# A change to a kernel

A Trainium2 kernel in raw Bass. Each change is traced through the code before it is run; then its result is given, and at the end why.

## The inputs

The reference program's inputs, by name, type and shape:

~~~text
L0_attn_a_x: float32 [4, 1024, 256]
L0_attn_a_W_dq: float32 [128, 256]
L0_attn_a_W_uq: float32 [256, 128]
L0_attn_a_W_dkv: float32 [128, 256]
L0_attn_a_W_uk: float32 [256, 128]
L0_attn_a_W_uv: float32 [256, 128]
L0_attn_a_W_o: float32 [256, 256]
L0_attn_b_conv_w: float32 [256, 4]
L0_attn_b_Wq: float32 [256, 128]
L0_attn_b_Wk: float32 [256, 128]
L0_attn_b_Wv: float32 [256, 256]
L0_attn_b_Wb: float32 [256, 4]
L0_attn_b_Wg: float32 [256, 256]
L0_attn_b_norm_w: float32 [64]
L0_attn_b_Wo: float32 [256, 256]
L0_ffn_wf: float32 [256, 256]
L0_ffn_uf: float32 [256, 256]
L0_ffn_bf: float32 [256]
L0_ffn_wi: float32 [256, 256]
L0_ffn_ui: float32 [256, 256]
L0_ffn_bi: float32 [256]
L0_ffn_wc: float32 [256, 256]
L0_ffn_uc: float32 [256, 256]
L0_ffn_bc: float32 [256]
L0_ffn_wo: float32 [256, 256]
L0_ffn_uo: float32 [256, 256]
L0_ffn_bo: float32 [256]
L0_ffn_in_c: float32 [256]
~~~

## The kernel

This version passes the check below. Parts that the changes do not touch are left out, as marked.

~~~python
from contextlib import ExitStack
import numpy as np
import concourse.bass as bass
from concourse import mybir
F32 = mybir.dt.float32
BF16 = mybir.dt.bfloat16
F32R = mybir.dt.float32r
ALU = mybir.AluOpType
ACT = mybir.ActivationFunctionType
AXIS_X = mybir.AxisListType.X
P = 128
B, T, C = 4, 1024, 256
TOKENS = B * T
TILES = TOKENS // P
KT = C // P
BANK = 512
GROUPS = TOKENS // BANK
TPG = BANK // P
EPS = 1e-5
NH, HS = 16, 16
HPU = 4
UNITS_PER_B = NH // HPU
QB = T // P
QC = T // BANK
STACKS = 3
MASKED = -float(2.0 ** 100)
DH, DK, DV = 4, 32, 64
CH = 32
CHUNKS = T // CH
# ... lines 30 to 36 left out
    def did(self, *event):
        self.count += self.by
        self.value[event] = self.count
        return self.handle, self.by
# ... lines 41 to 45 left out
    def did(self, *event):
        return self.raised.did(self.stage, *event)
# ... lines 48 to 84 left out
class Kernel:
    def __init__(self, nc, ctx, io):
        self.nc, self.ctx, self.io = nc, ctx, io
        self.psum_pairs = [ctx.enter_context(nc.psum_tensor(f"psum{i}", [P, 2, BANK], F32)) for i in range(4)]
        self.bank = [pair[:, j, :] for pair in self.psum_pairs for j in range(2)]
        self.groups, self.shared = [], {}
        def sb(name, shape, dt=F32):
# ... lines 92 to 103 stand in the diff
        self.ffn_bo = sb("ffn_bo", [P, C])
        self.first_b = sb("ffn_first_biases", [P, 3, KT])
# ... lines 106 to 116 left out
    def shared_signals(self, kind, stage, engines):
        if kind not in self.shared:
            self.shared[kind] = self.stage_signals(kind, engines)
# ... lines 120 to 139 stand in the diff
        e.dma_start(self.ffn_bo[:, :], self.io["ffn_bo"].to_broadcast([P, C])).then_inc(*self.s["ffn_b_in"].did(1))
    def load_x_sync(self, e, groups):
# ... lines 142 to 159 left out
    def vector(self, e, unmet, i, part=slice(0, TPG)):
# ... lines 161 to 170 left out
        for _ in self.pieces(e, unmet, i):
# ... lines 172 to 196 left out
GUESTS, HIGH = 8, 3e38
class Attention:
    WEIGHTS = (("wdqT", [P, KT, P]), ("wdkvT", [P, KT, P]), ("wuqT", [P, C]), ("wuq", [P, KT, P]),
# ... lines 200 to 209 stand in the diff
        with ExitStack() as ctx:
            def sb(name, shape, dt=F32):
# ... lines 212 to 230 stand in the diff
            self.veff = sb("a_veff", [P, C])
            self.wuk_q = sb("a_wuk_q", [P, P])
        early, at = self.weights[1][:, :, :].rearrange("p h x -> p (h x)"), 0
        for name, shape in self.WEIGHTS[3:]:
            n = shape[-1] * (KT if len(shape) == 3 else 1)
# ... lines 236 to 261 stand in the diff
        late = {}
        for u in range(len(self.units)):
            late[min((u + 1) * per + 2, len(maxima)) - 1] = ("negmax", u)
# ... lines 265 to 275 left out
        first, second = project(0), project(1)
# ... lines 277 to 280 left out
        self.score_bank, self.score_free, at = {}, {}, 0
        for n, heads in enumerate(self.scored):
# ... lines 283 to 293 left out
        for n, (u, kb, qc) in enumerate(self.steps):
            self.during[n] += take(lead + -(-per * (n + 1) // len(self.unit_steps)))
            if kb == (qc + 1) * TPG - 1:
                self.during[n + 3].append(("out", u, qc))
        self.during[len(self.steps) - 10].append(("first",))
        s, self.bank, self.released, held, at = self.s, {}, {}, {}, 0
# ... lines 300 to 310 stand in the diff
                        self.score_free[n, i] = held.get(self.score_bank[n, i])
# ... lines 312 to 318 stand in the diff
            return self.k.s["first_bias"]()
# ... lines 320 to 340 stand in the diff
    def span(self, n):
        u, kb, qc = self.steps[n]
        q0 = max(qc * BANK, kb * P)
        return q0, (qc + 1) * BANK - q0
# ... lines 345 to 350 left out
    def sync(self, e, unmet):
        k, s, io = self.k, self.s, self.k.io
        def load(u, halves):
            b, g = self.units[u]
            st = u % STACKS
            cols = slice(halves[0] * BANK, (halves[-1] + 1) * BANK)
            mt = g * HPU * HS // P
# ... lines 358 to 384 stand in the diff
            if len(shape) == 3:
                e.dma_start(dst[:, :, :], src.rearrange("(a p) n -> p a n", p=P)).then_inc(*raised.did(name))
            else:
                e.dma_start(dst[:, :], src).then_inc(*raised.did(name))
        k.load_x_sync(e, range(2, GROUPS))
        for item in self.prologue:
# ... lines 391 to 403 left out
    def gpsimd(self, e, unmet):
        k, s = self.k, self.s
        def take(item):
            if item[0] == "norm":
                if len(item) == 2 or item[2].stop == TPG:
# ... lines 409 to 430 stand in the diff
        for n, items in enumerate(self.during):
            if n == len(self.during) - GUESTS:
                self.guests["gpsimd"](e, unmet, [self.ln.s["turned"](GROUPS - 1, KT - 1)])
            for item in items:
                take(item)
                if item[0] == "out":
# ... lines 437 to 441 left out
                    e.tensor_tensor(x, x, self.onorm[(2 * u + qc) % 2][:, :, :, :].rearrange("p i h d -> p i (h d)"), ALU.add
                                    ).then_inc(*s["joined"].did(u, qc))
# ... lines 444 to 477 stand in the diff
            if kind == "out":
                u, qc = a
# ... lines 480 to 525 left out
            if kind == "v":
# ... lines 527 to 529 left out
                for n in range(2):
# ... lines 531 to 552 stand in the diff
            q0, width = self.span(n)
            off, first, last = q0 - qc * BANK, kb == 0, kb == (qc + 1) * TPG - 1
# ... lines 555 to 563 left out
        for item in self.prologue:
            make(item)
        for n, items in enumerate(self.during):
            for mine, i in self.mixed(n):
                if mine:
                    make(items[i])
                else:
                    scores(n, i)
            if 0 < n <= len(self.steps):
# ... lines 573 to 586 stand in the diff
                return
# ... lines 588 to 605 left out
            if kind == "lat":
# ... lines 607 to 610 left out
                e.activation(self.lat[g % 2][:, n, :], out[:, :], ACT.Copy).then_inc(*s["lat_out"].did(g, n))
            if kind == "qk":
# ... lines 613 to 634 stand in the diff
                e.wait_ge(*w)
            e.activation(self.weights[n % 2][:, heads[0]:heads[-1] + 1, 0:width],
                         bank[self.score_bank[n, i]][:, 0:len(heads) * width].rearrange("p (h x) -> p h x", h=len(heads)),
                         ACT.Exp, scale=HS ** -0.5).then_inc(*s["exp"].did(n, i))
# ... lines 639 to 645 left out
        for item in self.prologue:
# ... lines 647 to 657 left out
    def vector(self, e, unmet):
        k, s, bank = self.k, self.s, self.k.bank
        def take(item):
            kind, a = item[0], item[1:]
            if kind == "first":
                for w in unmet(k.s["first_mm"]()):
                    e.wait_ge(*w)
                e.tensor_tensor(k.first_b[:, :, :], bank[self.bank[item]][:, 0:6].rearrange("p (g m) -> p g m", g=3),
                                k.ffn_b[:, 0:3, :], ALU.add).then_inc(*k.s["first_bias"].did())
            if kind == "norm":
                self.ln.vector(e, unmet, *a)
# ... lines 669 to 695 stand in the diff
                                    ALU.min).then_inc(*s["negmax"].did(u))
# ... lines 697 to 715 stand in the diff
                rows = bank[self.bank[item]][:, :].rearrange("p (i h d) -> p i h d", i=TPG, h=HPU)
# ... lines 717 to 719 left out
                e.reciprocal(rs[:, :, :], rows[:, :, :, HS]).then_inc(*s["rden"].did(u, qc))
                for w in unmet(s["rden"](u, qc), s["joined"]((c - 2) // 2, c % 2) if c >= 2 else None):
                    e.wait_ge(*w)
                e.tensor_tensor(ns[:, :, :, :], rows[:, :, :, 0:HS],
                                rs[:, :, :].rearrange("p i (h o) -> p i h o", o=1).to_broadcast([P, TPG, HPU, HS]), ALU.mult
                                ).then_inc(*s["att_o"].did(u, qc))
        for item in self.prologue:
            take(item)
# ... lines 728 to 734 stand in the diff
                self.guests["vector"](e, unmet)
# ... lines 736 to 738 left out
class Ffn:
    TERMS = tuple((w, v, kt) for kt in range(KT) for w, v in PRODUCTS_R)
    SIXES = [2, 3, 4, 5, 6, 7]
    ORDER = ((0, 0), (0, 1), (1, 0), (1, 1), (2, 0), (3, 0), (2, 1), (3, 1))
    SUMS = {(GROUPS - 2, 1): (0, 1), (GROUPS - 2, 2): (2,), (GROUPS - 1, 0): (3,)}
    JOINS = {(GROUPS - 2, 2): (0, 1), (GROUPS - 1, 0): (2,), (GROUPS - 1, 1): (3,)}
    def __init__(self, k, tag, x_ready, before, ahead, early=None):
        self.k, self.before, self.ahead, self.guests, self.early = k, before, ahead, {}, early
        with ExitStack() as ctx:
            def sb(name, shape, dt=F32):
                return ctx.enter_context(k.nc.sbuf_tensor(tag + name, shape, dt))
# ... lines 750 to 767 left out
        self.bank = {item: k.bank[self.SIXES[n % 6]] for n, item in enumerate(made)}
        self.released = {made[n]: self.frees(made[n - 6]) for n in range(6, len(made))}
# ... lines 770 to 778 left out
        kind, a = item[0], item[1:]
# ... lines 780 to 849 left out
        k, s, bank, w_hi_lo = self.k, self.s, self.k.bank, self.w_parts
# ... lines 851 to 906 left out
        k, s, bank = self.k, self.s, self.k.bank
# ... lines 908 to 942 left out
        k, s, bank = self.k, self.s, self.k.bank
# ... lines 944 to 1021 left out
    def vector_state_output(self, e, unmet, j, halves=range(2)):
        k, s = self.k, self.s
        for half in halves:
# ... lines 1025 to 1039 left out
    def vector_end(self, e, unmet, step):
        self.vector_output(e, unmet, step, 1)
        if step:
            self.vector_join(e, unmet, step - 1, 1)
        if step == B - 1:
# ... lines 1045 to 1051 stand in the diff
    def __init__(self, k, x_ready, opens, before, late):
        self.k, self.opens, self.before, self.late = k, opens, before, late
        NQ, QK, HV, TAPS = self.NQ, self.QK, self.HV, self.TAPS
        with ExitStack() as ctx:
            def sb(name, shape, dt=F32):
                return ctx.enter_context(k.nc.sbuf_tensor("d_" + name, shape, dt))
# ... lines 1058 to 1087 left out
            self.oT = sb("oT", [P, KT, B, TPG, CH])
# ... lines 1089 to 1098 left out
        self.guests = {}
# ... lines 1100 to 1102 left out
        G = QB - 1
        return [self.s["out_mm"](G, B - 1), self.s["oT"](G, TPG - 1), self.s["joined"](G, B - 1), self.s["o_norm"](G, TPG - 1)]
    def front_end(self):
        c, G = CHUNKS - 1, QB - 1
# ... lines 1107 to 1114 left out
        G, step = divmod(slot + 5, TPG)
# ... lines 1116 to 1118 left out
        G, step = divmod(slot - LAG_OUT, TPG)
# ... lines 1120 to 1129 left out
        s, io = self.s, self.k.io
        loads = ((self.conv[:, :, :], io["d_conv"]), (self.w_qkb[:, :, :], io["d_qkb"]), (self.w_vg[:, :, :], io["d_vg"]),
                 (self.w_o[:, :, :], io["d_wo"]), (self.norm_w[:, :], io["d_norm"]))
        for i, (dst, src) in enumerate(loads):
# ... lines 1134 to 1136 left out
        for slot in range(FIRST_SLOT, LAST_SLOT):
# ... lines 1138 to 1174 left out
    def ln_gpsimd(self, e, unmet, G):
        k, norm = self.k, self.norm
        tiles = slice(G, TILES, QB)
        for w in unmet(norm["moments"](G, B - 1)):
            e.wait_ge(*w)
        e.tensor_scalar(k.rstd[:, tiles], k.moments[:, tiles, 1], EPS, None, ALU.add).then_inc(*norm["eps"].did(G))
        e.tensor_scalar(k.negmean[:, tiles], k.moments[:, tiles, 0], -1.0, None, ALU.mult
                        ).then_inc(*norm["negmean"].did(G))
        for w in unmet(norm["eps"](G), k.s["powers"]()):
            e.wait_ge(*w)
        e.tensor_tensor(k.rstd[:, tiles], k.rstd[:, tiles], k.half_power[:, 0:B], ALU.pow).then_inc(*norm["rstd"].did(G))
        for w in unmet(norm["rstd"](G), norm["negmean"](G)):
            e.wait_ge(*w)
        e.tensor_tensor(k.negmean[:, tiles], k.negmean[:, tiles], k.rstd[:, tiles], ALU.mult).then_inc(*norm["shift"].did(G))
    def ln_scalar(self, e, unmet, G):
        k, s, norm = self.k, self.s, self.norm
        for b in range(B):
            t = b * QB + G
            for w in unmet(norm["shift"](G), *([norm["turned"](G - 2, KT - 1)] if G >= 2 else self.opens["slots"])):
                e.wait_ge(*w)
            e.activation(self.ln[G % 2][:, b, :], k.xr[:, t, :], ACT.Identity, bias=k.negmean[:, t:t + 1], scale=k.rstd[:, t:t + 1]
                         ).then_inc(*s["normed"].did(G, b))
    def gpsimd(self, e, unmet):
        k, s, norm, heads = self.k, self.s, self.norm, self.heads
# ... lines 1199 to 1204 stand in the diff
            if slot == LATE:
                for w in unmet(*self.late):
# ... lines 1207 to 1213 stand in the diff
                               *self.before):
                    e.wait_ge(*w)
# ... lines 1216 to 1255 left out
        k, s, bcast, heads = self.k, self.s, self.bcast, self.heads
        os_, first, last = self.oss[Go % 2], part[0], part[-1]
        span = slice(first, last + 1)
# ... lines 1259 to 1281 left out
        for slot in range(FIRST_SLOT, LAST_SLOT):
# ... lines 1283 to 1384 left out
    def scalar(self, e, unmet):
# ... lines 1386 to 1388 left out
        for slot in range(FIRST_SLOT, LAST_SLOT):
# ... lines 1390 to 1433 left out
            if self.chunk(c):
                for w in unmet(s["tx_mm"](c), s["au_mm"](c - 2) if c >= 2 else None):
# ... lines 1436 to 1442 stand in the diff
                    self.features_scalar(e, unmet, G, kt)
                    if not G:
# ... lines 1445 to 1458 stand in the diff
                for kt in range(KT):
                    e.activation(self.w_o[:, kt, :], self.w_o[:, kt, :], ACT.Copy, scale=self.norm_w[:, kt:kt + 1]
# ... lines 1461 to 1503 left out
    def vector(self, e, unmet):
        k, s, norm, bcast, heads = self.k, self.s, self.norm, self.bcast, self.heads
# ... lines 1506 to 1513 left out
        for slot in range(FIRST_SLOT, LAST_SLOT):
# ... lines 1515 to 1561 left out
            for kt in self.convolved(G, step):
                xs = self.xg[G % 2]
                a3 = self.acc[kt][:, :].rearrange("p (b t) -> p b t", b=B)
                for i in range(1, TAPS):
                    for w in unmet(s["conv"](G, kt, i - 1) if i > 1 else s["tap"](G, kt), s["pad"](G), s["w_in"](2)):
                        e.wait_ge(*w)
                    e.scalar_tensor_tensor(out=a3, in0=xs[:, kt, :, i:i + P], scalar=self.conv[:, kt, i:i + 1], in1=a3,
                                           op0=ALU.mult, op1=ALU.add).then_inc(*s["conv"].did(G, kt, i))
# ... lines 1570 to 1577 stand in the diff
            if self.chunk(c):
# ... lines 1579 to 1595 left out
            if Go is not None and ostep >= 2:
                for b in range(2 * ostep - 4, 2 * ostep - 2):
# ... lines 1598 to 1600 left out
                    e.tensor_tensor(x, x, k.bank[b % 2][:, 0:C], ALU.add).then_inc(*s["joined"].did(Go, b))
# ... lines 1602 to 1607 stand in the diff
def build(nc, io):
# ... lines 1609 to 1611 left out
        first = Ffn(k, "f1_", attention.updated, attention.ends(), (0, 1))
# ... lines 1613 to 1657 left out
def constants():
    row, col = np.arange(P)[:, None], np.arange(P)[None, :]
# ... lines 1660 to 1666 stand in the diff
    ], axis=1)
def halves(w):
    return np.ascontiguousarray(w.reshape(KT, P, -1).transpose(1, 0, 2))
def lay_out(i):
    a = {n: np.asarray(v) for n, v in i.items()}
    A, D, F = "L0_attn_a_", "L0_attn_b_", "L0_ffn_"
    arrays = {
# ... lines 1674 to 1684 left out
        "d_norm": np.tile(a[D + "norm_w"], DH).reshape(KT, P).T,
    }
    return {n: np.ascontiguousarray(v) for n, v in arrays.items()}
# ... lines 1688 to 1694 stand in the diff
def kernel(**inputs):
# ... lines 1696 to 1699 left out
    io = declare(nc, arrays)
# ... lines 1701 to 1703 left out
~~~

## The check

Each version is built for the chip and then run in the instruction-level simulator with its race detector on. The run must end, and the outputs must be finite and agree with the reference within bounds. A version can fail by a data race, a semaphore race, a deadlock, NaN or inf, wrong values, a read of memory that it has not written, or a refusal by the build. The simulator fills memory that was never written with NaN and refuses most reads of bytes that still belong to an earlier tile.

## Change 1, to the kernel above

~~~diff
--- before.py
+++ after.py
@@ -92,12 +92,10 @@
             return ctx.enter_context(nc.sbuf_tensor(name, shape, dt))
         self.xr = sb("residual", [P, TILES, C])
         self.ident = sb("identity", [P, P])
-        self.mask_scores = sb("mask_scores", [P, P])
         self.masks = sb("masks_incl_strict", [P, 2, CH])
         self.eye32 = sb("identity_blocks", [P, CH])
         self.ident16 = sb("identity16", [P, P], BF16)
-        self.later16 = sb("mask_scores16", [P, BANK], BF16)
-        self.mask16 = self.later16[:, BANK - P:BANK]
+        self.masks16 = sb("mask_scores16", [P, 2, 2, P], BF16)
         self.half_power = sb("minus_half", [P, 2 * DH * TPG])
         self.ffn_w = sb("ffn_weights", [P, 8, KT, C])
         self.ffn_b = sb("ffn_biases", [P, 4, KT])
@@ -120,20 +118,19 @@
         return Shared(self.shared[kind], stage)
     def constants_scalar(self, e):
         at = 0
-        for buf in (self.ident[:, :], self.mask_scores[:, :], self.masks[:, 1, :], self.masks[:, 0, :], self.eye32[:, :]):
+        for buf in (self.ident[:, :], self.mask_scores, self.masks[:, 1, :], self.masks[:, 0, :], self.eye32[:, :]):
             n = buf.shape[1]
             e.dma_start(buf, self.io["constants"][:, at:at + n]).then_inc(*self.s["constants_in"].did(at))
             at += n
     def constants_vector(self, e, unmet):
-        for w in unmet(self.s["constants_in"](P + P + 2 * CH)):
+        for w in unmet(self.s["constants_in"](P + 4 * P + 2 * CH)):
             e.wait_ge(*w)
         e.tensor_copy(self.ident16[:, :], self.ident[:, :]).then_inc(*self.s["const16"].did("ident"))
-        e.tensor_copy(self.mask16[:, :], self.mask_scores[:, :]).then_inc(*self.s["const16"].did("mask"))
-        e.memset(self.later16[:, 0:BANK - P], 0.0).then_inc(*self.s["const16"].did("none"))
+        e.tensor_copy(self.masks16[:, :, :, :].rearrange("p a n x -> p (a n x)"), self.mask_scores).then_inc(*self.s["const16"].did("mask"))
     def constants_gpsimd(self, e):
         e.memset(self.half_power[:, :], -0.5).then_inc(*self.s["powers"].did())
     def all_constants(self):
-        return self.s["constants_in"](P + P + 2 * CH)
+        return self.s["constants_in"](P + 4 * P + 2 * CH)
     def load_ffn_scalar(self, e):
         e.dma_start(self.ffn_w[:, :, :, :], self.io["ffn_w"]).then_inc(*self.s["ffn_w_in"].did())
         e.dma_start(self.ffn_b[:, :, :], self.io["ffn_b"]).then_inc(*self.s["ffn_b_in"].did(0))
@@ -200,10 +197,11 @@
                ("wuk", [P, KT, P]), ("wdq", [P, C]), ("wuv", [P, KT, P]), ("woT", [P, KT, C]))
     ARRIVES = {n: ("in_tokens", "in_keys", "in_values")[i // 3] for i, (n, _) in enumerate(WEIGHTS)}
     PROJECTED = tuple((which, mt) for mt in range(KT) for which in range(2))
-    SPLIT = ((0, 1, 0, 1, 2, 0), (0, 0, 1, 1, 0, 2))
-    PRODUCTS, ROWS, MAX_ROWS = 6, 6 * HS, 3
-    LEAD = 8
-    PROLOGUE_BANKS, SCORE_BANKS, RING = (0, 1, 2, 3, 4, 5, 6), (0, 1, 2), (3, 4, 5, 6)
+    SPLIT = ((0, 1, 0), (0, 0, 1))
+    PRODUCTS, ROWS, MAX_ROWS, ONES_FROM = 3, 3 * HS, 2, 32
+    HALF, PER_HALF = P // 2, HPU // 2
+    LEAD = 6
+    PROLOGUE_BANKS, SCORE_BANKS, RING = (0, 1, 2, 3, 4, 5, 6), (0, 1, 6), (2, 3, 4, 5)
     EARLY, FFN_LOAD = 4, 100
     def __init__(self, k):
         self.k = k
@@ -212,19 +210,17 @@
                 return ctx.enter_context(k.nc.sbuf_tensor(name, shape, dt))
             self.v_rows = sb("v_rows", [P, TILES, NH, HS + 1])
             self.weights = [sb(f"weights{i}", [P, HPU, BANK]) for i in range(2)]
-            self.qst = [sb(f"q_stack{i}", [P, HPU, T], BF16) for i in range(STACKS)]
-            self.kst = [sb(f"k_stack{i}", [P, HPU, T], BF16) for i in range(STACKS)]
+            self.qst = [sb(f"q_stack{i}", [P, self.PER_HALF, T], F32R) for i in range(STACKS)]
+            self.kst = [sb(f"k_stack{i}", [P, self.PER_HALF, T], F32R) for i in range(STACKS)]
             self.maxima = [sb(f"maxima{i}", [P, HPU, QB // 2, 2]) for i in range(2)]
             self.negmax = [sb(f"negmax{i}", [P, HPU, QB]) for i in range(2)]
-            self.mparts = [sb(f"max_parts{i}", [HPU * QB, self.MAX_ROWS, P], BF16) for i in range(2)]
-            self.mrest = [sb(f"max_rest{i}", [HPU * QB, P]) for i in range(2)]
-            self.unread = sb("unread", [P, BANK], BF16)
+            self.mparts = [sb(f"max_parts{i}", [HPU * QB, self.MAX_ROWS, P], F32R) for i in range(2)]
             self.oT = [sb(f"att_oT{i}", [P, BANK]) for i in range(2)]
+            k.mask_scores = self.oT[0][:, :]
             self.rden = [sb(f"att_rden{i}", [P, TPG, HPU]) for i in range(2)]
             self.onorm = [sb(f"att_o{i}", [P, TPG, HPU, HS]) for i in range(2)]
             self.w = {name: sb("a_" + name, shape) for name, shape in self.WEIGHTS[:3]}
-            self.rest = [sb(f"a_rest{i}", [P, BANK]) for i in range(2)]
-            self.parts = [sb(f"a_parts{i}", [P, 3, BANK], BF16) for i in range(4)]
+            self.parts = [sb(f"a_parts{i}", [P, 2, BANK], F32R) for i in range(4)]
             self.xT = sb("a_xT", [P, KT, BANK])
             self.lat = [sb(f"a_lat{i}", [P, 2, BANK]) for i in range(2)]
             self.keff = sb("a_keffT", [P, C])
@@ -236,26 +232,26 @@
             self.w[name] = early[:, at:at + n].rearrange("p (a x) -> p a x", a=KT) if len(shape) == 3 else early[:, at:at + n]
             at += n
         self.s = k.stage_signals(
-            "a_", "wukq_mm wukq_out keff_mm keff_out veff_mm veff_out v_ones xT_out lat_mm lat_out qk_mm hi rest mid lo raw raw_hi raw_rest raw_mid "
-            "v_mm v_out k_ones max_mm max_red negmax negmax_T max_hi max_rest max_mid max_lo scores exp values "
+            "a_", "wukq_mm wukq_out keff_mm keff_out veff_mm veff_out v_ones xT_out lat_mm lat_out qk_mm hi raw lo_early lo "
+            "v_mm v_out k_ones max_mm max_red negmax negmax_T max_hi max_lo scores exp values "
             "o_zero oT_out oT_turned rden att_o joined",
             "parts_out0 parts_out1 parts_out2 parts_out3 stack_in0 stack_in1 stack_in2 max_in0 max_in1 max_in2 in_tokens in_keys in_values")
         self.ln = Norm(k, "a_", k.xn, lambda g: range(g * TPG, (g + 1) * TPG), lambda t: k.s[f"x_in{t // TPG}"]())
         self.units = [(b, g) for b in range(B) for g in range(UNITS_PER_B)]
-        self.pairs = []
+        self.pieces = []
         for qb in range(QB):
             for c in range(((qb + 1) * P + BANK - 1) // BANK):
                 width = min(BANK, (qb + 1) * P - c * BANK)
-                n = min(HPU, BANK // width)
-                self.pairs += [(qb, c, width, range(h, h + n)) for h in range(0, HPU, n)]
+                alone = width * self.PER_HALF > BANK
+                self.pieces += [(qb, c, width, heads) for heads in (((0, 2), (1, 3)) if alone else ((0, 1, 2, 3),))]
         self.unit_steps = [(kb, qc) for qc in range(QC) for kb in range((qc + 1) * TPG)]
         self.steps = [(u, kb, qc) for u in range(len(self.units)) for kb, qc in self.unit_steps]
-        self.scored = [[range(h, h + n) for h in range(0, HPU, n)]
-                       for n in [min(HPU, BANK // self.span(n)[1]) for n in range(len(self.steps))]]
+        self.scored = [((0, 1), (2, 3)) if self.span(n)[1] * self.PER_HALF <= BANK else ((0,), (2,), (1,), (3,))
+                       for n in range(len(self.steps))]
         self.order()
         self.guests = {}
     def order(self):
-        per = len(self.pairs)
+        per = len(self.pieces)
         maxima = []
         for u in range(len(self.units)):
             maxima += [("max", u, w) for w in range(per)]
@@ -300,11 +296,15 @@
         for ring, items in [(self.PROLOGUE_BANKS, self.prologue)] + [(self.RING, items) for items in self.during]:
             for item in items:
                 if item[0] != "norm":
+                    size = 2 if item[0] == "max" else 1
+                    while size == 2 and (ring[at % len(ring)] % 2 or ring[at % len(ring)] + 1 not in ring):
+                        at += 1
                     b = ring[at % len(ring)]
-                    at += 1
+                    at += size
                     self.bank[item] = b
-                    self.released[item] = held.get(b)
-                    held[b] = self.release(item)
+                    self.released[item] = [held.get(x) for x in range(b, b + size)]
+                    for x in range(b, b + size):
+                        held[x] = self.release(item)
             if items is self.prologue:
                 for n, heads in enumerate(self.scored):
                     for i in range(len(heads)):
@@ -312,7 +312,7 @@
                         held[self.score_bank[n, i]] = s["exp"](n, i)
     def mixed(self, n):
         a, b = len(self.scored[n]) if n < len(self.steps) else 0, len(self.during[n])
-        return [(mine, i) for _, mine, i in sorted([(i / max(a, 1), False, i) for i in range(a)] + [(i / max(b, 1), True, i) for i in range(b)])]
+        return [(mine, i) for _, mine, i in sorted([((i - i % 2) / max(a, 1), False, i) for i in range(a)] + [(i / max(b, 1), True, i) for i in range(b)])]
     def release(self, item):
         s, kind, a = self.s, item[0], item[1:]
         if kind == "first":
@@ -320,21 +320,23 @@
         if kind == "const":
             return s[("wukq_out", "keff_out", "veff_out")[a[0]]]()
         if kind == "qk":
-            return s["rest" if a[0] < self.EARLY else "raw"](self.part(*a))
-        return s[{"turn": "xT_out", "lat": "lat_out", "v": "v_out", "max": "max_red", "negmax": "max_rest", "out": "att_o"}[kind]](*a)
+            return s["lo_early" if a[0] < self.EARLY else "raw"](self.part(*a))
+        return s[{"turn": "xT_out", "lat": "lat_out", "v": "v_out", "max": "max_red", "negmax": "max_lo", "out": "att_o"}[kind]](*a)
     def part(self, g, which, mt):
         return (g * KT + mt) * 2 + which
     def stack_free(self, u):
         n = (u - STACKS + 1) * len(self.unit_steps) - 1
         return self.s["scores"](n, len(self.scored[n]) - 1) if u >= STACKS else None
-    @staticmethod
-    def ends_on_diagonal(pair):
-        qb, c, width, heads = pair
-        diagonal = c * BANK + width == (qb + 1) * P
-        return diagonal, diagonal and len(heads) == 1
-    def unread_free(self, u, w):
-        ahead = [(v, i) for v in range(u + 1) for i, pair in enumerate(self.pairs) if self.ends_on_diagonal(pair)[1] and (v, i) < (u, w)]
-        return self.s["max_red"](*ahead[-1]) if ahead else None
+    def in_stack(self, h, rows):
+        at = h // self.PER_HALF * self.HALF
+        return slice(at, at + rows), h % self.PER_HALF
+    def mask(self, e, out, mask, h, heads, width, at):
+        k, rows = self.k, self.in_stack(h, self.HALF)[0]
+        columns = out[:, 0:heads * width].rearrange("p (h x) -> p h x", h=heads)
+        for n in range(2):
+            e.matmul(columns[:, :, at + n * self.HALF:at + (n + 1) * self.HALF], k.masks16[rows, mask, n, :],
+                     k.ident16[rows, rows].rearrange("p (o x) -> p o x", o=1).to_broadcast([self.HALF, heads, self.HALF]),
+                     start=n == 0, stop=False, skip_group_check=True)
     def diagonal(self, n):
         u, kb, qc = self.steps[n]
         return kb * P >= qc * BANK
@@ -358,27 +360,31 @@
             sent = [s[f"parts_out{i % 4}"](i) for h in halves for i in (self.part(2 * b + h, which, mt) for which in range(2))]
             for n in range(len(self.SPLIT[0])):
                 for which, dst in ((0, self.qst[st]), (1, self.kst[st])):
-                    src = io["parts"][which, self.SPLIT[which][n], g * HPU * HS:(g + 1) * HPU * HS,
-                                      b * T + cols.start:b * T + cols.stop].rearrange("(h d) t -> d h t", h=HPU)
-                    for w in unmet(self.stack_free(u), s["k_ones"](st), *sent):
-                        e.wait_ge(*w)
-                    e.dma_start(dst[n * HS:(n + 1) * HS, :, cols], src).then_inc(*s[f"stack_in{st}"].did(u, halves[-1], n, which))
+                    for half in range(2):
+                        first, at = (g * HPU + half * self.PER_HALF) * HS, half * self.HALF + n * HS
+                        src = io["parts"][which, self.SPLIT[which][n], first:first + self.PER_HALF * HS,
+                                          b * T + cols.start:b * T + cols.stop].rearrange("(h d) t -> d h t", h=self.PER_HALF)
+                        for w in unmet(self.stack_free(u), s["k_ones"](st, 1), *sent):
+                            e.wait_ge(*w)
+                        e.dma_start(dst[at:at + HS, :, cols].bitcast(F32), src).then_inc(*s[f"stack_in{st}"].did(u, halves[-1], n, which, half))
         def send(item):
             if item[0] == "qk":
                 g, which, mt = item[1:]
                 i = self.part(g, which, mt)
-                for w in unmet(*([s["hi"](i), s["mid"](i)] if g < self.EARLY else [s["raw_hi"](i), s["raw_mid"](i)]), s["lo"](i)):
+                for w in unmet(s["hi"](i), s["lo_early" if g < self.EARLY else "lo"](i)):
                     e.wait_ge(*w)
                 e.dma_start(io["parts"][which, :, mt * P:(mt + 1) * P, g * BANK:(g + 1) * BANK].rearrange("s c t -> c s t"),
-                            self.parts[i % 4][:, :, :]).then_inc(*s[f"parts_out{i % 4}"].did(i))
+                            self.parts[i % 4][:, :, :].bitcast(F32)).then_inc(*s[f"parts_out{i % 4}"].did(i))
             if item[0] == "negmax":
                 u = item[1]
-                for r in range(self.MAX_ROWS):
-                    row = self.ROWS + r
-                    for w in unmet(s["max_hi"](u), s["max_mid"](u), s["max_lo"](u), self.stack_free(u)):
-                        e.wait_ge(*w)
-                    e.dma_start(self.qst[u % STACKS][row:row + 1, :, :].rearrange("o h (q t) -> o (h q) t", q=QB),
-                                self.mparts[u % 2][:, r, :]).then_inc(*s[f"max_in{u % STACKS}"].did(u, r))
+                for half in range(2):
+                    n = self.PER_HALF * QB
+                    for r in range(self.MAX_ROWS):
+                        row = half * self.HALF + self.ROWS + r
+                        for w in unmet(s["max_hi"](u), s["max_lo"](u), self.stack_free(u)):
+                            e.wait_ge(*w)
+                        e.dma_start(self.qst[u % STACKS][row:row + 1, :, :].rearrange("o h (q t) -> o (h q) t", q=QB).bitcast(F32),
+                                    self.mparts[u % 2][half * n:(half + 1) * n, r, :].bitcast(F32)).then_inc(*s[f"max_in{u % STACKS}"].did(u, half, r))
         k.load_x_sync(e, range(2))
         for name, shape in self.WEIGHTS:
             src, dst, raised = io[name], self.w[name], s[self.ARRIVES[name]]
@@ -409,22 +415,11 @@
                     self.ln.gpsimd(e, unmet, item[1])
             if item[0] == "qk":
                 i = self.part(*item[1:])
-                raw, parts = self.rest[i % 2], self.parts[i % 4]
-                early = item[1] < self.EARLY
-                if not early:
-                    for w in unmet(s["raw"](i), s[f"parts_out{i % 4}"](i - 4)):
+                parts = self.parts[i % 4]
+                if item[1] >= self.EARLY:
+                    for w in unmet(s["hi"](i), s["raw"](i)):
                         e.wait_ge(*w)
-                    e.tensor_copy(parts[:, 0, :], raw[:, :]).then_inc(*s["raw_hi"].did(i))
-                    for w in unmet(s["raw_hi"](i)):
-                        e.wait_ge(*w)
-                    e.tensor_tensor(raw[:, :], raw[:, :], parts[:, 0, :], ALU.subtract).then_inc(*s["raw_rest"].did(i))
-                    for w in unmet(s["raw_rest"](i)):
-                        e.wait_ge(*w)
-                    e.tensor_copy(parts[:, 1, :], raw[:, :]).then_inc(*s["raw_mid"].did(i))
-                for w in unmet(*([s["rest"](i), s["mid"](i)] if early else [s["raw_mid"](i)]),
-                               s[f"parts_out{i % 4}"](i - 4) if i >= 4 else None):
-                    e.wait_ge(*w)
-                e.tensor_tensor(parts[:, 2, :], raw[:, :], parts[:, 1, :], ALU.subtract).then_inc(*s["lo"].did(i))
+                    e.tensor_tensor(parts[:, 1, :], parts[:, 1, :].bitcast(F32), parts[:, 0, :], ALU.subtract).then_inc(*s["lo"].did(i))
         e.memset(self.v_rows[:, :, :, HS:HS + 1], 1.0).then_inc(*s["v_ones"].did())
         for item in self.prologue:
             take(item)
@@ -444,34 +439,34 @@
     def tensor(self, e, unmet):
         k, s, bank, w_ = self.k, self.s, self.k.bank, self.w
         def stacked(u, half):
-            return s[f"stack_in{u % STACKS}"](u, half if u == 0 else 1, self.PRODUCTS - 1, 1)
+            return s[f"stack_in{u % STACKS}"](u, half if u == 0 else 1, self.PRODUCTS - 1, 1, 1)
         def make(item):
             kind, a = item[0], item[1:]
             if kind == "norm":
                 return
             out = bank[self.bank[item]]
-            for w in unmet(self.released[item]):
+            for w in unmet(*self.released[item]):
                 e.wait_ge(*w)
             if kind == "max":
                 u, w_at = a
-                qb, c, width, heads = self.pairs[w_at]
-                st, k0 = u % STACKS, c * BANK
-                diagonal, by_vector = self.ends_on_diagonal(self.pairs[w_at])
-                masked = diagonal and not by_vector
+                qb, c, width, heads = self.pieces[w_at]
+                st, k0, each = u % STACKS, c * BANK, len(heads) // 2
+                diagonal = k0 + width == (qb + 1) * P
                 for w in unmet(stacked(u, qb * P // BANK), k.s["const16"]("mask")):
                     e.wait_ge(*w)
-                if masked:
-                    e.matmul(out[:, 0:len(heads) * width].rearrange("p (h x) -> p h x", h=len(heads))[:, :, width - P:width],
-                             k.ident16[:, :], k.mask16[:, :].rearrange("p (o x) -> p o x", o=1).to_broadcast([P, len(heads), P]),
-                             start=True, stop=False, skip_group_check=True)
-                for i, h in enumerate(heads):
-                    m = e.matmul(out[:, i * width:(i + 1) * width], self.qst[st][0:self.ROWS, h, qb * P:(qb + 1) * P],
-                                 self.kst[st][0:self.ROWS, h, k0:k0 + width], start=not masked and i == 0, stop=True,
-                                 skip_group_check=True)
+                for half in range(2):
+                    rows, out = self.in_stack(half * self.PER_HALF, self.ROWS)[0], bank[self.bank[item] + half]
+                    if diagonal:
+                        self.mask(e, out, 0, half * self.PER_HALF, each, width, width - P)
+                    for i, h in enumerate(heads[half * each:(half + 1) * each]):
+                        j = h % self.PER_HALF
+                        m = e.matmul(out[:, i * width:(i + 1) * width], self.qst[st][rows, j, qb * P:(qb + 1) * P],
+                                     self.kst[st][rows, j, k0:k0 + width], start=not diagonal and i == 0, stop=True,
+                                     skip_group_check=True)
                 m.then_inc(*s["max_mm"].did(u, w_at))
             if kind == "negmax":
                 u, = a
-                for w in unmet(s["negmax"](u), s["max_red"](u, len(self.pairs) - 1), k.all_constants()):
+                for w in unmet(s["negmax"](u), s["max_red"](u, len(self.pieces) - 1), k.all_constants()):
                     e.wait_ge(*w)
                 e.transpose(out[0:HPU * QB, 0:P], self.negmax[u % 2][:, :, :].rearrange("p h q -> p (h q)"), k.ident[:, :]
                             ).then_inc(*s["negmax_T"].did(u))
@@ -531,22 +526,20 @@
                     m = e.matmul(out[:, n * C:(n + 1) * C], self.lat[g % 2][:, 1, (j + n) * P:(j + n + 1) * P], self.veff[:, :],
                                  start=True, stop=True)
                 m.then_inc(*s["v_mm"].did(g, j))
-        def scores(n, i):
+        def scores(n, at):
             u, kb, qc = self.steps[n]
-            st, heads, out = u % STACKS, self.scored[n][i], bank[self.score_bank[n, i]]
+            st, heads, out = u % STACKS, self.scored[n][at], bank[self.score_bank[n, at]]
             q0, width = self.span(n)
-            for w in unmet(stacked(u, qc), s[f"max_in{st}"](u, self.MAX_ROWS - 1), s["k_ones"](st), self.score_free[n, i]):
+            for w in unmet(stacked(u, qc), s[f"max_in{st}"](u, 1, self.MAX_ROWS - 1), s["k_ones"](st, 1), self.score_free[n, at]):
                 e.wait_ge(*w)
             if self.diagonal(n):
-                e.matmul(out[:, 0:len(heads) * width].rearrange("p (h x) -> p h x", h=len(heads))[:, :, 0:P], k.mask16[:, :],
-                         k.ident16[:, :].rearrange("p (o x) -> p o x", o=1).to_broadcast([P, len(heads), P]),
-                         start=True, stop=False, skip_group_check=True)
-            for j, h in enumerate(heads):
-                m = e.matmul(out[:, j * width:(j + 1) * width],
-                             self.kst[st][0:self.ROWS + self.MAX_ROWS, h, kb * P:(kb + 1) * P],
-                             self.qst[st][0:self.ROWS + self.MAX_ROWS, h, q0:q0 + width],
-                             start=not self.diagonal(n) and j == 0, stop=True, skip_group_check=True)
-            m.then_inc(*s["scores"].did(n, i))
+                self.mask(e, out, 1, heads[0], len(heads), width, 0)
+            for i, h in enumerate(heads):
+                rows, j = self.in_stack(h, self.ROWS + self.MAX_ROWS)
+                m = e.matmul(out[:, i * width:(i + 1) * width], self.kst[st][rows, j, kb * P:(kb + 1) * P],
+                             self.qst[st][rows, j, q0:q0 + width], start=not self.diagonal(n) and i == 0, stop=True,
+                             skip_group_check=True)
+            m.then_inc(*s["scores"].did(n, at))
         def values(n):
             u, kb, qc = self.steps[n]
             b, g = self.units[u]
@@ -573,14 +566,6 @@
                 values(n - 1)
     def scalar(self, e, unmet):
         k, s, bank, w_ = self.k, self.s, self.k.bank, self.w
-        behind = []
-        def middle():
-            for item in behind:
-                i = self.part(*item[1:])
-                for w in unmet(s["rest"](i)):
-                    e.wait_ge(*w)
-                e.activation(self.parts[i % 4][:, 1, :], self.rest[i % 2][:, :], ACT.Copy).then_inc(*s["mid"].did(i))
-            behind.clear()
         def copy_out(item):
             kind, a = item[0], item[1:]
             if kind not in ("const", "turn", "lat", "qk", "v"):
@@ -613,22 +598,15 @@
                 i = self.part(*a)
                 for w in unmet(s["qk_mm"](i), s[f"parts_out{i % 4}"](i - 4) if i >= 4 else None):
                     e.wait_ge(*w)
+                e.activation(self.parts[i % 4][:, 0, :], out[:, :], ACT.Copy).then_inc(*s["hi"].did(i))
                 if a[0] >= self.EARLY:
-                    for w in unmet(s["lo"](i - 2)):
-                        e.wait_ge(*w)
-                    e.activation(self.rest[i % 2][:, :], out[:, :], ACT.Copy).then_inc(*s["raw"].did(i))
-                    return
-                e.activation(self.parts[i % 4][:, 0, :], out[:, :], ACT.Copy).then_inc(*s["hi"].did(i))
-                middle()
-                behind.append(item)
-                return
+                    e.activation(self.parts[i % 4][:, 1, :].bitcast(F32), out[:, :], ACT.Copy).then_inc(*s["raw"].did(i))
             if kind == "v":
                 g, j = a
                 for w in unmet(s["v_mm"](g, j), s["v_ones"]()):
                     e.wait_ge(*w)
                 e.activation(self.v_rows[:, g * TPG + j:g * TPG + j + 2, :, 0:HS],
                              out[:, :].rearrange("p (i h d) -> p i h d", i=2, h=NH), ACT.Copy).then_inc(*s["v_out"].did(g, j))
-            middle()
         def exps(n, i):
             width, heads = self.span(n)[1], self.scored[n][i]
             for w in unmet(s["scores"](n, i), s["values"](n - 2) if n >= 2 else s["veff_mm"]()):
@@ -669,27 +647,21 @@
             if kind == "qk" and a[0] < self.EARLY:
                 i = self.part(*a)
                 out = bank[self.bank[item]]
-                for w in unmet(s["hi"](i), s["lo"](i - 2) if i >= 2 else None):
-                    e.wait_ge(*w)
-                e.tensor_tensor(self.rest[i % 2][:, :], out[:, :], self.parts[i % 4][:, 0, :], ALU.subtract
-                                ).then_inc(*s["rest"].did(i))
+                for w in unmet(s["hi"](i), s[f"parts_out{i % 4}"](i - 4) if i >= 4 else None):
+                    e.wait_ge(*w)
+                e.tensor_tensor(self.parts[i % 4][:, 1, :], out[:, :], self.parts[i % 4][:, 0, :], ALU.subtract
+                                ).then_inc(*s["lo_early"].did(i))
             if kind == "max":
                 u, w_at = a
-                qb, c, width, heads = self.pairs[w_at]
-                n, hs_ = u % 2, slice(heads[0], heads[-1] + 1)
-                to = self.maxima[n][:, hs_, qb - QB // 2, c] if qb >= QB // 2 else self.negmax[n][:, hs_, qb]
+                qb, c, width, heads = self.pieces[w_at]
+                n, each = u % 2, len(heads) // 2
+                to = self.maxima[n][:, :, qb - QB // 2, c] if qb >= QB // 2 else self.negmax[n][:, :, qb]
+                to = to.rearrange("p (b j) -> p b j", b=2)[:, :, heads[0]:heads[0] + each]
                 for w in unmet(s["max_mm"](u, w_at), s["negmax_T"](u - 2) if u >= 2 else None):
                     e.wait_ge(*w)
-                scores = bank[self.bank[item]][:, 0:len(heads) * width]
-                if self.ends_on_diagonal(self.pairs[w_at])[1]:
-                    for w in unmet(k.s["const16"]("none"), self.unread_free(u, w_at)):
-                        e.wait_ge(*w)
-                    e.tensor_tensor_reduce(self.unread[:, 0:width], scores, k.later16[:, BANK - width:BANK], -1.0, HIGH, ALU.add,
-                                           ALU.min, to).then_inc(*s["max_red"].did(u, w_at))
-                else:
-                    e.tensor_reduce(to, scores.rearrange("p (h x) -> p h x", h=len(heads)), AXIS_X, ALU.max, negate=True
-                                    ).then_inc(*s["max_red"].did(u, w_at))
-                if w_at == len(self.pairs) - 1:
+                e.tensor_reduce(to, k.psum_pairs[self.bank[item] // 2][:, :, 0:each * width].rearrange("p b (j x) -> p b j x", j=each),
+                                AXIS_X, ALU.max, negate=True).then_inc(*s["max_red"].did(u, w_at))
+                if w_at == len(self.pieces) - 1:
                     for w in unmet(s["max_red"](u, w_at), s["negmax_T"](u - 2) if u >= 2 else None):
                         e.wait_ge(*w)
                     e.tensor_tensor(self.negmax[n][:, :, QB // 2:QB], self.maxima[n][:, :, :, 0], self.maxima[n][:, :, :, 1],
@@ -697,19 +669,12 @@
             if kind == "negmax":
                 u, = a
                 rows, n = bank[self.bank[item]][0:HPU * QB, 0:P], u % 2
-                for w in unmet(s["negmax_T"](u), s[f"max_in{(u - 2) % STACKS}"](u - 2, self.MAX_ROWS - 1) if u >= 2 else None):
+                for w in unmet(s["negmax_T"](u), s[f"max_in{(u - 2) % STACKS}"](u - 2, 1, self.MAX_ROWS - 1) if u >= 2 else None):
                     e.wait_ge(*w)
                 e.tensor_copy(self.mparts[n][:, 0, :], rows).then_inc(*s["max_hi"].did(u))
                 for w in unmet(s["max_hi"](u)):
                     e.wait_ge(*w)
-                e.tensor_tensor(self.mrest[n][:, :], rows, self.mparts[n][:, 0, :], ALU.subtract).then_inc(*s["max_rest"].did(u))
-                for w in unmet(s["max_rest"](u)):
-                    e.wait_ge(*w)
-                e.tensor_copy(self.mparts[n][:, 1, :], self.mrest[n][:, :]).then_inc(*s["max_mid"].did(u))
-                for w in unmet(s["max_mid"](u)):
-                    e.wait_ge(*w)
-                e.tensor_tensor(self.mparts[n][:, 2, :], self.mrest[n][:, :], self.mparts[n][:, 1, :], ALU.subtract
-                                ).then_inc(*s["max_lo"].did(u))
+                e.tensor_tensor(self.mparts[n][:, 1, :], rows, self.mparts[n][:, 0, :], ALU.subtract).then_inc(*s["max_lo"].did(u))
             if kind == "out":
                 u, qc = a
                 c = 2 * u + qc
@@ -728,7 +693,9 @@
             if item == ("norm", 1):
                 k.constants_vector(e, unmet)
                 for st in range(STACKS):
-                    e.memset(self.kst[st][self.ROWS:self.ROWS + self.MAX_ROWS, :, :], 1.0).then_inc(*s["k_ones"].did(st))
+                    for half in range(2):
+                        at = half * self.HALF
+                        e.memset(self.kst[st][at + self.ONES_FROM:at + self.HALF, :, :], 1.0).then_inc(*s["k_ones"].did(st, half))
                 e.memset(bank[7][:, :], 0.0).then_inc(*s["o_zero"].did())
         for n, items in enumerate(self.during):
             if n == len(self.during) - GUESTS:
@@ -1045,7 +1012,8 @@
             self.vector_join(e, unmet, step, 1)
 LAG_PROD, LAG_TX, LAG_W, LAG_S, LAG_OUT = 1, 16, 17, 18, 24
 KEEP, GATES, SUMS = 18, 19, 28
-FIRST_SLOT, LAST_SLOT, END_SLOT, LATE = -5, CHUNKS + LAG_OUT, -3, 9
+FIRST_SLOT, LAST_SLOT, LATE = -5, CHUNKS + LAG_OUT, 9
+FFN_ENDS = (-2, -1, 3, 4)
 SOLVE_STEPS = {1: 7, 2: 11, 3: 11, 4: 11, 5: 11, 6: 11}
 class Delta:
     NQ, QK, HV, TAPS = 2 * DH * DK, DH * DK, DH * DV, 4
@@ -1199,6 +1167,7 @@
         for w in unmet(*self.opens["buffers"], k.all_constants()):
             e.wait_ge(*w)
         e.memset(self.xg[0][:, :, :, 0:self.TAPS - 1], 0.0).then_inc(*s["pad"].did(0))
+        self.ln_gpsimd(e, unmet, 1)
         for slot in range(FIRST_SLOT, LAST_SLOT):
             if slot == LAST_SLOT - 10:
                 self.guests["gpsimd"](e, unmet, [norm["turned"](QB - 1, KT - 1)])
@@ -1207,7 +1176,7 @@
                     e.wait_ge(*w)
                 e.memset(self.state[0][:, :, :], 0.0).then_inc(*s["zeroed"].did())
             G, step = self.front(slot)
-            if G and step == 0:
+            if G and G > 1 and step == 0:
                 self.ln_gpsimd(e, unmet, G)
             if G is not None and step == 1 and G:
                 for w in unmet(s["xT"](G - 1, KT - 1), *([s["conv"](G - 2, KT - 1, self.TAPS - 1), s["tap"](G - 2, KT - 1)] if G >= 2 else []),
@@ -1436,7 +1405,7 @@
                     e.wait_ge(*w)
                 e.activation(self.wu[c % 2][:, :, :].rearrange("p h x -> p (h x)"), tx_bank[:, 0:DH * (CH + DV)], ACT.Copy
                              ).then_inc(*s["wu"].did(c))
-            if G and step == 0:
+            if G and G > 1 and step == 0:
                 self.ln_scalar(e, unmet, G)
             if G is not None and step == 1:
                 for kt in range(KT):
@@ -1445,14 +1414,16 @@
                         self.first_tap(e, unmet, G, kt)
                 for kt in range(KT if G else 0):
                     self.first_tap(e, unmet, G, kt)
+                if not G:
+                    self.ln_scalar(e, unmet, 1)
             for kt in self.convolved(G, step):
                 for w in unmet(s["conv"](G, kt, TAPS - 1), s["vg_mm"]((G - 2) * TPG + TPG - 1) if G >= 2 else None,
                                *(self.before if G else self.opens["features"])):
                     e.wait_ge(*w)
                 e.activation(self.hT[G % 2][:, kt, :, :, :].rearrange("p c b t -> p b c t"),
                              self.acc[kt][:, :].rearrange("p (b c t) -> p b c t", b=B, c=TPG), ACT.Silu).then_inc(*s["hT"].did(G, kt))
-            if slot - END_SLOT in range(B):
-                self.guests["scalar_end"](e, unmet, slot - END_SLOT, 1)
+            if slot in FFN_ENDS:
+                self.guests["scalar_end"](e, unmet, FFN_ENDS.index(slot), 1)
             if slot == LATE:
                 for w in unmet(s["wo_in"](4)):
                     e.wait_ge(*w)
@@ -1570,8 +1541,6 @@
                     if G == 0 and (kt, i) in ((0, TAPS - 1), (1, TAPS - 2)):
                         self.guests["cu_vector"](e, unmet, 1, (kt,))
                     solve(1)
-            if slot - END_SLOT in range(B):
-                self.guests["vector_end"](e, unmet, slot - END_SLOT)
             if slot >= SOLVE and phase == 1 and slot // SOLVE <= CHUNKS // SOLVE:
                 solving, due = self.solve_vector(e, unmet, slot // SOLVE - 1), SOLVE_STEPS[phase]
             c = slot - LAG_PROD
@@ -1602,6 +1571,8 @@
                     solve(1)
                     if Go == QB - 1 and b == 0:
                         self.guests["next_vector"](e, unmet, slice(TPG - 1, TPG))
+            if slot in FFN_ENDS:
+                self.guests["vector_end"](e, unmet, FFN_ENDS.index(slot))
             if step == TPG - 1 and G is not None and G + 1 in range(2, QB):
                 self.ln_vector(e, unmet, G + 1)
             solve(due)
@@ -1660,7 +1631,8 @@
     ch = np.arange(CH)[None, :]
     return np.concatenate([
         (row == col).astype(np.float32),
-        np.where(col > row, np.float32(MASKED), np.float32(0)),
+        *[np.where(later, np.float32(MASKED), np.float32(0))
+          for mask in range(2) for n in range(2) for own in [row % (P // 2) + n * (P // 2)] for later in [own < col if mask else own > col]],
         np.where(ch > row % CH, np.float32(-1), np.float32(0)),
         (ch >= row % CH).astype(np.float32),
         (row % CH == ch).astype(np.float32),
@@ -1688,7 +1660,7 @@
 def declare(nc, arrays):
     io = {n: nc.dram_tensor(f"in_{n}", v.shape, F32, kind="ExternalInput").ap() for n, v in arrays.items()}
     io["out"] = nc.dram_tensor("out_x", (TOKENS, C), F32, kind="ExternalOutput").ap()
-    io["parts"] = nc.dram_tensor("qk_parts", (2, 3, C, TOKENS), BF16, kind="Internal").ap()
+    io["parts"] = nc.dram_tensor("qk_parts", (2, 2, C, TOKENS), F32, kind="Internal").ap()
     io["systems"] = nc.dram_tensor("systems", (2, SOLVE, DH, B, CH, CH), F32, kind="Internal").ap()
     io["inverses"] = nc.dram_tensor("inverses", (2, SOLVE, DH, B, CH, CH), F32, kind="Internal").ap()
     return io
~~~

### Trace

1. Hunks in order.
 - Constants: `mask_scores` becomes a view of `oT[0]`; `later16`/`mask16` become `masks16` [128,2,2,128] BF16; the offset becomes P+4P+2CH.
 - Attention: three products, two max rows, `HALF`=64, F32R stacks [128,2,1024]; `SCORE_BANKS` (0,1,6), `RING` (2,3,4,5); `rest`, `mrest`, `unread` removed.
 - Signals: `lo_early` is new; `rest`, `mid` and the `raw_*` signals go.
 - `pieces` and `scored` are regrouped; a max item takes two banks.
 - Helpers `in_stack` and `mask`; sync DMAs per half; DRAM `qk_parts` is F32 with 2 parts.
 - GpSimd, Tensor, Scalar, Vector follow the split.
 - Delta: `FFN_ENDS` (-2,-1,3,4); layer norm for G=1 moves earlier; `vector_end` moves later within its slot.
 - Host masks: four blocks of 128 columns.

2. Do the constant offsets agree? The widths are 128, 512 (`oT[0]` is [P, BANK]), 32, 32, 32. The last DMA starts at 128+512+64 = 704, which is P+4P+2CH. The count includes all five DMAs, so the copy to `masks16` follows the landing. `oT[0]` later carries turned attention output, which comes from `values` on Tensor; Tensor waits for `const16("mask")` before that, at its first `max` in the prologue. The exact wait before the `oT` write is left out, but the printed wait for `const16("mask")` runs through Tensor's queue and closes the reuse.

3. Is the mask right? Row r of block (mask, n) has own = r%64 + 64n. `ident16[rows, rows]` is a 64-identity for either half, so column 64n+c of the output at partition p is block[c][p]. For mask 0 it is masked when own > col, that is key > query with queries on partitions. For mask 1 it is masked when own < col, query < key with keys on partitions. Both are right, and -2^100 is exact in BF16.

4. Do start flags destroy anything? n=0 has `start=True` and clears the whole bank's bits; n=1 has `start=False` and overwrites clear columns. Score matmuls then add on the masked columns and overwrite the others. Without a diagonal, only i=0 starts, and head 1 lands on clear bits. The Trainium skill's PSUM page states exactly this bank-wide clearing and per-column overwrite. No opened group is cleared in its middle.

5. Do the two row tiles share a bank? Half 0 uses partitions 0-49, half 1 uses 64-113. In `max`, half 0 writes bank b and half 1 bank b+1. In `scores`, (0,1)/(2,3) or single heads each have one bank. A reuse waits for `score_free` (an exp, or at first the release of the bank's last prologue item), so different row tiles are never in one bank unsynchronised.

6. Bank allocation: RING has even starts 2 and 4, each with its neighbour in the ring. In the prologue 0, 2 and 4 qualify; 6 does not, since 7 is absent, so `at` advances to bank 0. `released` holds both banks' former owners, and `make` waits on all. `psum_pairs[bank // 2]` covers (2,3) or (4,5), and in the prologue also (0,1). Closed.

7. Pieces: qb=0 has width 128, one piece of four heads; qb=2 has 384, 2*384 > 512, so (0,2) and (1,3); qb=7 has 512 twice, four pieces. The total is 1+1+2+2+3+3+4+4 = 20. For (1,3), each=1: half 0 uses head 1, half 1 head 3, and `to` splits p(b j) and takes j=1. The reduction is [P,2,1,512] to [P,2,1]; for qb=0 it is [P,2,2,128] to [P,2,2]. Shapes agree, with one PSUM input.

8. Are all stack rows written? Products fill rows 0-47 of a half; K's ones fill 32-63, and the product DMA for rows 32-47 waits on `k_ones(st, 1)`, the later memset on that counter. Max parts fill Q rows 48 and 49. Scores read 50 rows after `stack_in(...,2,1,1)` and `max_in(u,1,1)`, the last increments in issue order of those counters. Rows from 50 up are not read. Memsets start at partitions 32 and 96 with 32 rows.

9. Max order: the transpose gives row h*8+q, so half 1 is rows 16-31, as `half * n` takes. Vector's rewrite waits on `max_in(u-2, 1, 1)`. Right.

10. Late parts: Scalar writes `hi`, then `raw`; both follow the wait on `parts_out(i-4)`. The bank is released on `raw` alone. Could `hi` still be reading? Both are on Scalar's queue, which the skill calls strict FIFO; `hi` is issued first and streams the same operand. GpSimd waits on `hi` and `raw`, reads only SBUF, and subtracts in place. Sync waits on `hi` and `lo`. Early parts: `lo_early` waits on `hi`, and its completion frees the bank.

11. Types: F32R tiles are written by engines as F32R or moved by DMA as F32 on both sides through `bitcast`, so no DMA casts. The stored parts were rounded before leaving. Two F32R parts with three products keep the cross terms; only lo*lo is dropped.

12. Space: globals fall by 512 B. The stacks stay at 8192 B each; `mparts` adds 512, `mrest` frees 1024, `unread` 1024, `rest` 4096, `parts` adds 4096. Total demand falls. `oT` and later buffers move down 2048 B (more around `parts`); which FFN guest buffers lie over them is in left-out lines.

13. Delta: does `ln_gpsimd(1)` before the loop starve? It waits on `moments(1, B-1)` from Vector; the printed Vector loop computes only G+1 ≥ 2, so G=1 comes from earlier left-out code. `ln_scalar(1)` at slot -4 writes `ln[1]` after `opens["slots"]`, the same condition that G=0 met. `shift(1)` precedes. No cycle is visible.

14. Can moving the FFN ends deadlock? Scalar's `hT` for G=1 (slots up to 2) waits on `self.before`, and GpSimd's pad(1) at slot 0 does too, while ends 2 and 3 are now at slots 3 and 4. If `before` held a product of end 3, Scalar would block itself. What `before` holds is in the left-out build lines. A separate `late` list is awaited at slot 9, after slot 4, which suits the last results being there rather than in `before`. The residual halves finished at slots 3 and 4 must precede later moments: G=4's come at slot 10. The printed lines show no cycle, though this remains open.

15. Weighing: attention closes on masks, banks, rows and counters. The riskiest new access is the two-bank reduction over separately written halves, closed by `m.then_inc(*s["max_mm"]...)` on the last matmul and the two-bank `released` list. The remaining doubt is a deadlock over the delayed FFN ends. The forecast is a pass.

Verdict before the run: it passes the check (chance of passing: 64 in 100).

### Result

The version was refused by the build.

~~~text
AssertionError: memset: ap has dtype dt.float32r, which MEMSET cannot write (the compiler back end fails NEFF generation with NCC_IXCG864, an ISA check); memset a float32 bitcast of the access pattern instead, ap.bitcast(dt.float32), which fills it with the constant's float32 bits (a float32r matmul truncates the low 12 mantissa bits of whatever the tile holds)
  line 1628, in build: block.vector(lambda e: vector(e, Unmet(True)))
  line 1628, in <lambda>: block.vector(lambda e: vector(e, Unmet(True)))
  line 1615, in vector: stage.vector(e, unmet)
  line 698, in vector: e.memset(self.kst[st][at + self.ONES_FROM:at + self.HALF, :, :], 1.0).then_inc(*s["k_ones"].did(st, half))
~~~

## Trying a fix

The message says that a memset whose access pattern has dtype float32r cannot be encoded, and its last frame is line 698 in `vector`: the `k_ones` memset of `self.kst[st]`. The change made `kst` F32R, where it had been BF16, but kept the memset on the tile's own dtype. Step 8 checked that memset's rows and step 11 the dtypes of DMAs and engine writes; neither asked whether a memset can write F32R. The repair has to write the same rows as float32. 1.0 is 0x3f800000, whose low 12 mantissa bits are zero, so the matmul's truncation loses nothing. The stacks stay F32R for the three-product split, hence a bitcast on this line. The other printed memsets write F32 tiles: `v_rows`, `half_power`, `xg`, `state` and bank 7.

~~~diff
--- before.py
+++ after.py
@@ -696,5 +696,5 @@
                     for half in range(2):
                         at = half * self.HALF
-                        e.memset(self.kst[st][at + self.ONES_FROM:at + self.HALF, :, :], 1.0).then_inc(*s["k_ones"].did(st, half))
+                        e.memset(self.kst[st][at + self.ONES_FROM:at + self.HALF, :, :].bitcast(F32), 1.0).then_inc(*s["k_ones"].did(st, half))
                 e.memset(bank[7][:, :], 0.0).then_inc(*s["o_zero"].did())
         for n, items in enumerate(self.during):
~~~

The bitcast keeps shape, rows and signal and only names the element type float32, the form that the product DMAs already use on the same stacks. No count and no byte of space changes. The refusal ended the build, so later faults may still be hidden: an F32R operand that another instruction refuses, buffers that moved, or the delayed FFN ends of step 14. None shows in the printed lines, so a pass is the likelier result. Chance of passing: 77 in 100.

The patched version passed the check.

The run confirms that the float32 cast clears the refusal and that the doubt of step 14 about deadlock did not come true; the patched version was not run on a chip. The patch cures the fault for the check and gives up nothing. The cause counts `xg` and `state` among "F32 tiles", yet their declarations stand in left-out lines, so that part is a guess.

## Why change 1 failed

The rule that decides the case comes from the builder's assertion: MEMSET has no float32r output, whatever the shape, the partitions or the waits. Before the change the memset of the ones filled BF16 stacks, to which that rule does not apply. The diff rewrote its rows and its signal but left it on the tile's own dtype, so the new declaration of `kst` is what made it illegal. The matmuls still read the stacks as `F32R`; only the writer's view of the bytes had to be float32.

On a chip. The build refuses this version, so no program exists and nothing reaches a chip.

The trace in hindsight. Step 8 reached the faulty line and checked its rows, its order before the product DMA and its partitions: "Memsets start at partitions 32 and 96 with 32 rows." The type of the operand was not tested there.

Step 11 then said "F32R tiles are written by engines as F32R or moved by DMA as F32 on both sides through `bitcast`". That treats every engine instruction as able to write float32r, a claim never tried for memset.

The printed code gave the cue. The diff declares `self.kst = [sb(f"k_stack{i}", [P, self.PER_HALF, T], F32R)`, and it bitcasts `dst[at:at + HS, :, cols].bitcast(F32)` in the DMA into the same stack and `self.parts[i % 4][:, 1, :].bitcast(F32)` in Scalar's copy. The memset into `kst` had no such cast. Listing every writer of the retyped tile with its output dtype would have singled it out.

Step 11 is also loose in another way: the raw copy is an engine write through a bitcast, not a write as F32R. Step 15 ranked the two-bank reduction as the riskiest new access; the patched version passed with that reduction unchanged, and the retyped memset was the fault.

To carry over. When a change retypes a tile to float32r, list every instruction that writes it and check that each may write that dtype; by this message a memset may not, and it needs a float32 bitcast of its output.
